# A change to a kernel

A Trainium2 kernel in Tile. Each change is traced through the code before it is run; then its result is given, and at the end why.

## The reference

~~~python
import numpy as np
import jax
import jax.numpy as jnp
def _softmax(x, axis=-1):
    return jax.nn.softmax(x, axis=axis)
def _gelu(x):
    return jax.nn.gelu(x, approximate=True)
def _silu(x):
    return jax.nn.silu(x)
def _sigmoid(x):
    return jax.nn.sigmoid(x)
def _layernorm(x, axis=-1, eps=1e-05):
    m = jnp.mean(x, axis=axis, keepdims=True)
    v = jnp.var(x, axis=axis, keepdims=True)
    return (x - m) / jnp.sqrt(v + eps)
def _scatter_add(tgt, idx, src, axis=0):
    return tgt.at[idx].add(src)
def _segment_sum(src, seg, n):
    return jax.ops.segment_sum(src, seg, n)
kernel_name = 'mk_gnn_ffn_d1_gnn_r8_ff7541'
def setup_inputs(seed: int=0):
    np.random.seed(seed)
    _w = jnp.asarray
    def _rec_inputs():
        import jax
        import jax.numpy as jnp
        _gk = jax.random.key(seed)
        x = -8.776e-05 + 1 * jax.random.normal(jax.random.fold_in(_gk, 1), (1250, 512), jnp.float32)
        _s = jax.random.randint(jax.random.fold_in(_gk, 2), (20000,), 0, 1250, jnp.int32)
        _d = jax.random.randint(jax.random.fold_in(_gk, 3), (20000,), 0, 1250, jnp.int32)
        _loop = jnp.arange(1250, dtype=jnp.int32)
        src = jnp.concatenate([_s, _d, _loop])
        dst = jnp.concatenate([_d, _s, _loop])
        _o = jnp.argsort(dst, stable=True)
        src = src[_o]
        dst = dst[_o]
        return (x, src, dst)
    x, src, dst = _rec_inputs()
    def _L0_gnn_setup():
        import jax, jax.numpy as jnp
        import numpy as np
        N, E, D = (1250, 20000, 512)
        def _graph_conv_max(x, src, dst, W_rel, b, W_root):
            agg = jax.ops.segment_max(x[src], dst, num_segments=N)
            agg = jnp.where(jnp.isfinite(agg), agg, 0.0)
            return agg @ W_rel.T + b + x @ W_root.T
        key = jax.random.key(seed)
        ks = jax.random.split(key, 8)
        x = jax.random.normal(ks[0], (N, D), dtype=jnp.float32)
        edge_index = jax.random.randint(ks[1], (2, E), 0, N, dtype=jnp.int64)
        s = 1.0 / np.sqrt(D)
        W1_rel = jax.random.uniform(ks[2], (D, D), jnp.float32, -s, s)
        b1 = jax.random.uniform(ks[3], (D,), jnp.float32, -s, s)
        W1_root = jax.random.uniform(ks[4], (D, D), jnp.float32, -s, s)
        W2_rel = jax.random.uniform(ks[5], (D, D), jnp.float32, -s, s)
        b2 = jax.random.uniform(ks[6], (D,), jnp.float32, -s, s)
        W2_root = jax.random.uniform(ks[7], (D, D), jnp.float32, -s, s)
        return {'x': x, 'edge_index': edge_index, 'W1_rel': W1_rel, 'b1': b1, 'W1_root': W1_root, 'W2_rel': W2_rel, 'b2': b2, 'W2_root': W2_root}
    _L0_gnn_all = _L0_gnn_setup()
    _L0_gnn_in = {k: v for k, v in _L0_gnn_all.items() if k in ('W1_rel', 'b1', 'W1_root', 'W2_rel', 'b2', 'W2_root')}
    del _L0_gnn_all
    def _L0_ffn_setup():
        import jax, jax.numpy as jnp
        import numpy as np
        B, T, D = (4, 1024, 512)
        E, F, CAP = (8, 256, 512)
        key = jax.random.key(seed)
        ks = jax.random.split(key, 6)
        s = 0.02
        return {'x': jax.random.normal(ks[0], (B, T, D), dtype=jnp.float32), 'Wr': jax.random.normal(ks[1], (D, E), dtype=jnp.float32) * s, 'W1': jax.random.normal(ks[2], (E, D, F), dtype=jnp.float32) * s, 'b1': jax.random.normal(ks[3], (E, F), dtype=jnp.float32) * s, 'W2': jax.random.normal(ks[4], (E, F, D), dtype=jnp.float32) * s, 'b2': jax.random.normal(ks[5], (E, D), dtype=jnp.float32) * s}
    _L0_ffn_all = _L0_ffn_setup()
    _L0_ffn_in = {k: v for k, v in _L0_ffn_all.items() if k in ('Wr', 'W1', 'b1', 'W2', 'b2')}
    del _L0_ffn_all
    return {'x': x, 'src': src, 'dst': dst, 'L0_gnn_W1_rel': _L0_gnn_in['W1_rel'], 'L0_gnn_b1': _L0_gnn_in['b1'], 'L0_gnn_W1_root': _L0_gnn_in['W1_root'], 'L0_gnn_W2_rel': _L0_gnn_in['W2_rel'], 'L0_gnn_b2': _L0_gnn_in['b2'], 'L0_gnn_W2_root': _L0_gnn_in['W2_root'], 'L0_ffn_Wr': _L0_ffn_in['Wr'], 'L0_ffn_W1': _L0_ffn_in['W1'], 'L0_ffn_b1': _L0_ffn_in['b1'], 'L0_ffn_W2': _L0_ffn_in['W2'], 'L0_ffn_b2': _L0_ffn_in['b2']}
def reference(x, src, dst, L0_gnn_W1_rel, L0_gnn_b1, L0_gnn_W1_root, L0_gnn_W2_rel, L0_gnn_b2, L0_gnn_W2_root, L0_ffn_Wr, L0_ffn_W1, L0_ffn_b1, L0_ffn_W2, L0_ffn_b2):
    import jax
    import jax.numpy as jnp
    def _L0_gnn_ref(x, edge_index, W1_rel, b1, W1_root, W2_rel, b2, W2_root):
        import jax, jax.numpy as jnp
        import numpy as np
        N, E, D = (1250, 20000, 512)
        def _graph_conv_max(x, src, dst, W_rel, b, W_root):
            agg = jax.ops.segment_max(x[src], dst, num_segments=N)
            agg = jnp.where(jnp.isfinite(agg), agg, 0.0)
            return agg @ W_rel.T + b + x @ W_root.T
        src, dst = (edge_index[0], edge_index[1])
        h = jax.nn.relu(_graph_conv_max(x, src, dst, W1_rel, b1, W1_root))
        h = jax.nn.relu(_graph_conv_max(h, src, dst, W2_rel, b2, W2_root))
        return h
    def _L0_ffn_ref(x, Wr, W1, b1, W2, b2):
        import jax, jax.numpy as jnp
        import numpy as np
        B, T, D = (4, 1024, 512)
        E, F, CAP = (8, 256, 512)
        Bb, Tt, Dd = x.shape
        N = Bb * Tt
        C = min(CAP, N)
        x_flat = x.reshape(N, Dd)
        logits = x_flat @ Wr
        probs = jax.nn.softmax(logits, axis=0)
        vals, idx = jax.lax.top_k(probs.T, C)
        selected = x_flat[idx]
        h = jax.nn.gelu(jnp.einsum('ecd,edf->ecf', selected, W1) + b1[:, None, :], approximate=False)
        out_e = jnp.einsum('ecf,efd->ecd', h, W2) + b2[:, None, :]
        weighted = vals[..., None] * out_e
        output = jnp.zeros_like(x_flat).at[idx.reshape(-1)].add(weighted.reshape(-1, Dd))
        return output.reshape(Bb, Tt, Dd)
    edge_index = jnp.stack([src, dst])
    x = x + _L0_gnn_ref(_layernorm(x, axis=-1), edge_index, L0_gnn_W1_rel, L0_gnn_b1, L0_gnn_W1_root, L0_gnn_W2_rel, L0_gnn_b2, L0_gnn_W2_root)
    x = x + _L0_ffn_ref(_layernorm(x, axis=-1)[None], L0_ffn_Wr, L0_ffn_W1, L0_ffn_b1, L0_ffn_W2, L0_ffn_b2)[0]
    return x
_drawn_inputs = setup_inputs
def setup_inputs(seed=0):
    import zlib
    import numpy as np
    out = dict(_drawn_inputs(seed))
    spreads = {}
    factors = {'L0_gnn_b1': 6.703,
     'L0_gnn_b2': 3.95,
     'L0_ffn_Wr': 8.0,
     'L0_ffn_W1': 8.0,
     'L0_ffn_b1': 64.0,
     'L0_ffn_W2': 8.0,
     'L0_ffn_b2': 64.0}
    for name, (base, spread) in spreads.items():
        noise = np.random.default_rng([zlib.crc32(name.encode()), seed]).standard_normal(out[name].shape)
        drawn = base * np.exp(spread * noise) if base else spread * noise
        out[name] = jnp.asarray(drawn.astype(out[name].dtype))
    for name, factor in factors.items():
        out[name] = (out[name] * factor).astype(out[name].dtype)
    return out
~~~

## The kernel

This version passes the check below. Parts that the changes do not touch are left out, as marked.

~~~python
from contextlib import ExitStack
import concourse.bass as bass
import concourse.tile as tile
from concourse import mybir
from concourse.bass import ds
from concourse.masks import make_identity
from concourse._compat import with_exitstack
F32 = mybir.dt.float32
I32 = mybir.dt.int32
BF16 = mybir.dt.bfloat16
AF = mybir.ActivationFunctionType
ALU = mybir.AluOpType
AX = mybir.AxisListType
PSUM = bass.MemoryType.PSUM
DRAM = bass.MemoryType.DRAM
P = 128
NEG = -3.0e38
NEGT = -1.0e30
# ... lines 19 to 28 left out
def fast_gnn(tc, ctx, sh, io, y_d):
    nc = tc.nc
    x, src, dst = io["x"], io["src"], io["dst"]
    ident, ones_row, ones_col = sh["ident"], sh["ones_row"], sh["ones_col"]
    TN, NT = sh["TN"], len(sh["rows"])
    N, D = x.shape
    KC = D // P
    LE = src.shape[1]
    NE = P * LE
    EPS = 1e-5
    BN, NB, BR = TN, NT, TN + 1
    C = NB * BR
# ... lines 41 to 46 stand in the diff
    G = 4
    FRW = max(w for w in range(64, 200) if NE % w == 0)
    NF = NE // FRW
    dram = ctx.enter_context(tc.tile_pool(name="fdram", bufs=1, space=DRAM))
    keep = ctx.enter_context(tc.tile_pool(name="fkeep", bufs=1))
    dve, act, pe, pool = (InOrder(tc, e) for e in (nc.vector, nc.scalar, nc.tensor, nc.gpsimd))
    key_d = dram.tile([1, NE + W], F32, name="key_d")
    table_d = [dram.tile([C + 2, D], F32, name=f"table{i}_d") for i in range(2)]
    root_d = [dram.tile([N, D], F32, name=f"root{i}_d") for i in range(2)]
    idx_d = dram.tile([NT, NR * TN], BF16, name="idx_d")
    rest_d = dram.tile([N, W], F32, name="rest_d")
    late_d = dram.tile([N, D], F32, name="ovf_d")
    acc = keep.tile([P, NT, D], F32, name="acc")
    ohs = keep.tile([P, NT, NR * TN], BF16, name="ohs")
    yT = ohs.rearrange("p t n -> p (t n)")[:, :2 * KC * N].bitcast(F32).rearrange("p (c n) -> p c n", c=KC)
    flag_i = keep.tile([1, 1], I32, name="flag_i")
    gctx = ctx.enter_context(ExitStack())
    gw = gctx.enter_context(tc.tile_pool(name="gw", bufs=1))
    gk = gctx.enter_context(tc.tile_pool(name="gwork", bufs=2))
    hp = gctx.enter_context(tc.tile_pool(name="hist", bufs=4))
    small = gctx.enter_context(tc.tile_pool(name="small", bufs=3))
    ps_t = gctx.enter_context(tc.tile_pool(name="ps_t", bufs=2, space=PSUM))
    ps_m = gctx.enter_context(tc.tile_pool(name="ps_m", bufs=2, space=PSUM))
    ps_q = gctx.enter_context(tc.tile_pool(name="ps_q", bufs=2, space=PSUM))
# ... lines 71 to 73 left out
    with nc.allow_non_contiguous_dma(reason="first of every row"):
        nc.sync.dma_start(fr_i, dst_q[:, 0:1].rearrange("q o -> o q"))
    scratch = hp.tile([P, G * D], F32, name="hb")
# ... lines 77 to 82 left out
    x_t = x.rearrange("(t p) d -> p t d", p=TN)
    for k, (t0, t1) in enumerate(((0, 3), (3, 6), (6, NT))):
        for p0, p1 in SPLIT:
# ... lines 86 to 91 stand in the diff
    q_i = gw.tile([P, NT], I32, name="q_i")
    first_i = gw.tile([P, NT], I32, name="first_i")
    slot_i = gw.tile([P, NT], I32, name="slot_i")
    nat_i = gw.tile([P, NT, K0], I32, name="nat_i")
    for whole in (q_i, first_i, slot_i, nat_i):
        pool.memset(whole, 0)
    iota_w = gw.tile([P, W], F32, name="iota_w")
    pool.iota(iota_w, pattern=[[1, W]], base=0, channel_multiplier=0,
              allow_small_or_imprecise_dtypes=True)
    bins = iota_w[:, :NBIN]
# ... lines 102 to 104 left out
    top_c = gw.tile([P, NB, R], F32, name="top_c")
    pool.iota(top_c, pattern=[[-BR, NB], [0, R]], base=C, channel_multiplier=0,
              allow_small_or_imprecise_dtypes=True)
# ... lines 108 to 118 stand in the diff
    pool.memset(last, 0.0)
    pool.memset(last[:, TN - 1:TN], 1.0)
    ones_b = gw.tile([P, TN], BF16, name="ones_b")
# ... lines 122 to 125 left out
                       pattern=[[1, TN]], channel_multiplier=-1)
    lim = gw.tile([P, NBIN], F32, name="lim")
# ... lines 128 to 155 stand in the diff
    fr_f = gw.tile([1, NF], F32, name="fr_f")
    dve.tensor_copy(fr_f, fr_i)
    pfr = ps_m.tile([P, D], F32, name="pm")
    pe.matmul(pfr[:TN, :NF], ones_row[:, :TN], fr_f, start=True, stop=True)
    dve.tensor_single_scalar(b_i, s_i, 1049, op=ALU.mult)
    dve.tensor_single_scalar(b_i, b_i, 17, op=ALU.logical_shift_right)
    dve.tensor_tensor(key, s_i, b_i, op=ALU.add)
    dve.tensor_scalar(key, key, -1.0, float(C), op0=ALU.mult, op1=ALU.add)
# ... lines 164 to 171 left out
    found = hp.tile([P, G * D], F32, name="hb").bitcast(I32)[:, :NT * FRW].rearrange(
# ... lines 173 to 183 left out
    dve.tensor_tensor(bad[:, 1:2], df[:, 0:1], plf, op=ALU.is_lt)
    nreal = gw.tile([P, 1], F32, name="nreal")
# ... lines 186 to 191 stand in the diff
        dve.bn_aggr(mvs[:TN, t, :], st[:TN])
    def spread(t0, t1):
        dve.tensor_scalar_add(rstd[:TN, t0:t1], mvs[:TN, t0:t1, 1], EPS)
# ... lines 195 to 203 stand in the diff
            pe.transpose(pt[:, c, :TN], rows[:, c * P:(c + 1) * P], ident[:TN, :TN])
# ... lines 205 to 217 stand in the diff
    def counted(t):
# ... lines 219 to 241 stand in the diff
        wins.append(win)
    pnx = ps_m.tile([P, D], F32, name="pm")
# ... lines 244 to 254 stand in the diff
    dve.tensor_scalar(pad[:TN], deg[:TN], 0.5, float(C), op0=ALU.is_lt, op1=ALU.add)
# ... lines 256 to 266 stand in the diff
        dve.scalar_tensor_tensor(keys[:TN], iota_w[:TN], deg[:TN, t:t + 1], wins[t][:TN],
                                 op0=ALU.is_lt, op1=ALU.mult)
        top = gk.tile([P, NB, 8], F32, name="top")
        for b in range(NB):
            cand = keys
            if b:
                cand = gk.tile([P, W], F32, name="cand")
                dve.scalar_tensor_tensor(cand[:TN], keys[:TN], float(C - BR * b), keys[:TN],
                                         op0=ALU.is_le, op1=ALU.mult)
            dve.max(top[:TN, b, :], cand[:TN])
        sel = gk.tile([P, NR], F32, name="sel")
        dve.tensor_max(sel[:TN].rearrange("p (b r) -> p b r", r=R), top[:TN, :, :R], none_c[:TN])
        loc = gk.tile([P, NR], F32, name="loc")
        dve.tensor_sub(loc[:TN], top_c[:TN].rearrange("p b r -> p (b r)"), sel[:TN])
        pt = ps_t.tile([P, KC, P], F32, name="pt")
        pe.transpose(pt[:NR, 0, :TN], loc[:TN], ident[:TN, :TN])
        lt = gk.tile([P, TN], BF16, name="lt")
        act.copy(lt[:NR, :], pt[:NR, 0, :TN])
        nc.sync.dma_start(idx_d[t:t + 1, :].rearrange("o (k n) -> (o k) n", n=TN), lt[:NR, :])
        nc.sync.dma_start(ohs[:BR, t, :], idx_d[t:t + 1, :].to_broadcast([BR, NR * TN]))
        cur = keys
        for k in list(range(0, NR - 8, 8)) + [NR - 8]:
            new = gk.tile([P, W], F32, name="new")
# ... lines 290 to 292 left out
        ov = gk.tile([P, 8], F32, name="ov")
        dve.max(ov[:TN], cur[:TN])
        dve.tensor_scalar(nat_i[:TN, t, :], ov[:TN, :K0], -1.0, pad[:TN, t:t + 1],
                          op0=ALU.mult, op1=ALU.add)
        dve.memset(ov[:, K0:], -1.0)
        dve.match_replace(out=rest[:TN, t, :], in_to_replace=ov[:TN], in_values=cur[:TN],
                          imm_value=0.0)
        dve.tensor_scalar(junk[:TN, :W], rest[:TN, t, :], 0.5, None, op0=ALU.is_gt, op1=ALU.add,
                          accum_out=left[:TN, t:t + 1])
# ... lines 302 to 350 stand in the diff
                      left[:TN].unsqueeze(2).to_broadcast([TN, NT, NBIN]), op=ALU.is_equal)
    cum = gw.tile([P, NT + 1, NBIN], BF16, name="cum")
# ... lines 353 to 358 stand in the diff
    nbt = NT * NBIN
    pe.matmul(pos[:TN, :nbt], lower_b[:TN, :], ohc[:TN].rearrange("p t k -> p (t k)"),
# ... lines 361 to 363 left out
    tot = gw.tile([P, NBIN], F32, name="tot")
    dve.tensor_copy(tot[:TN], ptot[:TN, :NBIN])
# ... lines 366 to 372 stand in the diff
    slot = gw.tile([P, NT], F32, name="slot")
    dve.reduce_sum(slot[:TN], at[:TN], axis=AX.X)
    dve.tensor_copy(slot_i[:TN], slot[:TN])
    puts = []
    for t in range(NT):
        put = pool.indirect_dma_start(
            out=rest_d[:, :], out_offset=bass.IndirectOffsetOnAxis(ap=slot_i[:TN, t:t + 1], axis=0),
            in_=rest[:TN, t, :], in_offset=None)
# ... lines 381 to 396 stand in the diff
        nk = -(-CAPS[i] // 8)
        ov = gk.tile([P, nk * 8], F32, name=f"lov{nk}")
        for k in range(nk):
            dve.max(ov[:TN, k * 8:k * 8 + 8], cur[:TN])
            if k + 1 < nk:
                new = gk.tile([P, W], F32, name="lnew")
                dve.match_replace(out=new[:TN], in_to_replace=ov[:TN, k * 8:k * 8 + 8],
                                  in_values=cur[:TN], imm_value=0.0)
                cur = new
# ... lines 406 to 544 stand in the diff
    nc = tc.nc
    x, src, dst = io["x"], io["src"], io["dst"]
    ident, ones_row, ones_col = sh["ident"], sh["ones_row"], sh["ones_col"]
    TN, rows = sh["TN"], sh["rows"]
    NT = len(rows)
    N, D = x.shape
    KC = D // P
    NP = NT * P
    LE = src.shape[1]
    NE = P * LE
    EPS = 1e-5
    G = 4
    keep = ctx.enter_context(tc.tile_pool(name="keep", bufs=1))
    dram = ctx.enter_context(tc.tile_pool(name="dram", bufs=1, space=DRAM))
    xs = keep.tile([P, NT, D], F32, name="xs")
    yT = keep.tile([P, KC, N], F32, name="yT")
    gctx = ctx.enter_context(ExitStack())
    keep = gctx.enter_context(tc.tile_pool(name="wkeep", bufs=1))
# ... lines 563 to 587 left out
    with tc.tile_pool(name="srt", bufs=1) as sp, tc.tile_pool(name="srt2", bufs=2) as sp2, \
            tc.tile_pool(name="srt_ps", bufs=1, space=PSUM) as pp:
# ... lines 590 to 622 left out
        pieces = [(c0, min(512, NP - c0)) for c0 in range(0, NP, 512)]
        dst_c = dst.rearrange("p j -> (p j)").rearrange("(c p) -> c p", p=P)
        src_c = src.rearrange("p j -> (p j)").rearrange("(c p) -> c p", p=P)
        def onehot(i):
# ... lines 627 to 630 left out
            oh = sp2.tile([P, NP], F32, name="oh")
# ... lines 632 to 638 left out
        with tc.For_i(0, n_trips, 1) as i:
            dc, oh = onehot(i)
# ... lines 641 to 644 left out
        with tc.For_i(0, n_trips, 1) as i:
            sc = sp2.tile([P, 1], I32, name="sc")
            nc.scalar.dma_start(sc, src_c[ds(i, 1), :].rearrange("o p -> p o"))
            dc, oh = onehot(i)
            tot = columns(oh, ones, "tot")
            ear = columns(oh, lower, "ear")
            at = sp2.tile([P, NP], F32, name="at")
# ... lines 652 to 663 left out
    with tc.tile_pool(name="seg", bufs=1) as sp, tc.tile_pool(name="seg2", bufs=2) as sp2, \
# ... lines 665 to 706 left out
        for t in range(NT):
# ... lines 708 to 711 left out
            row = sp2.tile([P, LE], F32, name="row")
# ... lines 713 to 722 left out
    ps_m = gctx.enter_context(tc.tile_pool(name="gps_m", bufs=3, space=PSUM))
    def normalized(t, dest):
        r = rows[t]
        st = small.tile([P, 6], F32, name="st")
# ... lines 727 to 742 left out
        weights = []
        for i, (rel, b, root) in enumerate(((io["w1_rel_t"], io["b1"], io["w1_root_t"]), (io["w2_rel_t"], io["b2"], io["w2_root_t"]))):
# ... lines 745 to 752 left out
        def root_part(layer, t):
            wroot, brow, _ = weights[layer]
            r = rows[t]
            pm = ps_m.tile([P, D], F32, name="pm")
            for c in range(KC):
                nc.tensor.matmul(pm[:r], yT[:, c, t * P:t * P + r], wroot[:, c, :],
                                 start=(c == 0), stop=False)
            nc.tensor.matmul(pm[:r], ones_row[:, :r], brow, start=False, stop=True)
            nc.scalar.copy(rootp[:r, t, :], pm[:r])
# ... lines 762 to 766 left out
                hb = hp.tile([P, G, D], F32, name="hb")
# ... lines 768 to 800 left out
        def conv(layer, t):
            flat = hist_d[layer].rearrange("p j d -> (p j) d")
            r = rows[t]
            ag = gk.tile([P, D], F32, name="ag", bufs=3)
            nc.gpsimd.indirect_dma_start(
                out=ag[:, :], out_offset=None, in_=flat,
                in_offset=bass.IndirectOffsetOnAxis(ap=end_i[:, t:t + 1], axis=0))
            nc.vector.tensor_scalar_mul(ag, ag, has[:, t:t + 1])
            agT = gk.tile([P, KC, P], F32, name="agT")
            transposed(t, ag, agT[:, :, :r])
            pm = ps_m.tile([P, D], F32, name="pm")
            for c in range(KC):
                nc.tensor.matmul(pm[:r], agT[:, c, :r], weights[layer][2][:, c, :],
                                 start=(c == 0), stop=(c == KC - 1))
            hs = gk.tile([P, D], F32, name="hs", bufs=3)
            nc.vector.tensor_add(hs[:r], pm[:r], rootp[:r, t, :])
            return hs
# ... lines 818 to 847 left out
def expert_choice(tc, ctx, sh, xs, yT, y_d, out):
    nc = tc.nc
    ident, node_tile, rows = sh["ident"], sh["TN"], sh["rows"]
    wr, fw1, fb1_t, fw2, fb2 = sh["wr"], sh["fw1"], sh["fb1_t"], sh["fw2"], sh["fb2"]
    E, D, F = fw1.shape
    N = out.shape[0]
    KC = D // P
    FC = F // P
    TN = node_tile
    NT = len(rows)
    CAP = min(512, N)
    R = P // E
# ... lines 860 to 867 left out
    ps_m = ctx.enter_context(tc.tile_pool(name="fps_m", bufs=3, space=PSUM))
# ... lines 869 to 884 left out
    for i, shift in enumerate((26, 22, 18, 14, 10, 6, 2, 0)):
# ... lines 886 to 903 left out
        pl = ps_m.tile([P, D], F32, name="pm")
# ... lines 905 to 920 left out
    def by_token(of, into, only=None):
# ... lines 922 to 938 left out
    rest = rp.tile([P, NT, E], F32, name="rest")
# ... lines 940 to 947 left out
    for i, shift in enumerate((26, 22, 18, 14, 10, 6, 2, 0)):
# ... lines 949 to 980 left out
        po = ps_m.tile([P, D], F32, name="pm")
# ... lines 982 to 984 left out
    at = rp.tile([P, NT, E], F32, name="at")
# ... lines 986 to 1002 left out
    def listed(e):
        pi = ps_x.tile([P, CC * 5], F32, name="pi")
        for t in range(NT):
            oh = rp2.tile([P, P], BF16, name="oh", bufs=4)
# ... lines 1007 to 1011 left out
        idx = rp2.tile([P, CC], I32, name="idx", bufs=3)
# ... lines 1013 to 1025 left out
    def expert(e, idx, val, ysel):
# ... lines 1027 to 1036 left out
        hT = rp2.tile([P, FC, CAP], F32, name="hT")
        for f in range(FC):
            ph = ps_m.tile([P, D], F32, name="pm")
# ... lines 1040 to 1042 left out
            nc.scalar.activation(hT[:, f, :], ph[:, :CAP], AF.Gelu,
                                 bias=fb1_s[:, e * FC + f:e * FC + f + 1])
        for c in range(CC):
            po = ps_m.tile([P, D], F32, name="pm")
# ... lines 1047 to 1088 left out
):
    nc = tc.nc
    N, D = x.shape
    io = {"x": x, "src": src, "dst": dst, "w1_rel_t": w1_rel_t, "b1": b1, "w1_root_t": w1_root_t,
          "w2_rel_t": w2_rel_t, "b2": b2, "w2_root_t": w2_root_t}
    const = ctx.enter_context(tc.tile_pool(name="const", bufs=1))
    dram = ctx.enter_context(tc.tile_pool(name="ydram", bufs=1, space=DRAM))
    y_d = [dram.tile([N, D], F32, name=f"y{i}_d") for i in range(2)]
    ident = const.tile([P, P], F32, name="ident")
    make_identity(nc, ident)
    ones_row = const.tile([1, P], F32, name="ones_row")
    nc.vector.memset(ones_row, 1.0)
    ones_col = const.tile([P, 1], F32, name="ones_col")
    nc.vector.memset(ones_col, 1.0)
    sh = {"ident": ident, "ones_row": ones_row, "ones_col": ones_col,
          "wr": wr, "fw1": fw1, "fb1_t": fb1_t, "fw2": fw2, "fb2": fb2}
    TN = 125
    assert N % TN == 0
    fast = dict(TN=TN, rows=[TN] * (N // TN))
    wide = dict(TN=P, rows=[min(P, N - t * P) for t in range((N + P - 1) // P)])
    flags = const.tile([1, 1], I32, name="flags")
    with ExitStack() as st:
        xs, yT, flag_i = fast_gnn(tc, st, {**sh, **fast}, io, y_d[0])
        nc.vector.tensor_copy(flags, flag_i)
        expert_choice(tc, st, {**sh, **fast}, xs, yT, y_d[0], out)
    n_again = nc.values_load(flags[0:1, 0:1], min_val=0, max_val=1)
    with tc.For_i(0, n_again, 1):
        with ExitStack() as st:
            xs, yT = general_gnn(tc, st, {**sh, **wide}, io, y_d[1])
            expert_choice(tc, st, {**sh, **wide}, xs, yT, y_d[1], out)
def kernel(**inputs):
    import numpy as np
    import concourse.bacc as bacc
    from concourse.bass_utils import run_bass_kernel_spmd as run
    a = {k: np.asarray(v) for k, v in inputs.items()}
    n, d = a["x"].shape
    n_edges = a["src"].shape[0]
# ... lines 1126 to 1131 left out
    e, f = a["L0_ffn_b1"].shape
    given = {
# ... lines 1134 to 1136 left out
        "w1_rel_t": flipped(a["L0_gnn_W1_rel"]),
# ... lines 1138 to 1150 left out
    for name, v in given.items():
        v = np.ascontiguousarray(v)
        arrays[f"in_{name}"] = v
        args.append(nc.dram_tensor(f"in_{name}", v.shape, mybir.dt.from_np(v.dtype), kind="ExternalInput").ap())
    args.append(nc.dram_tensor("out_0", (n, d), F32, kind="ExternalOutput").ap())
# ... lines 1156 to 1159 left out
~~~

## The check

Each version is built for the chip and then run in the instruction-level simulator with its race detector on. The run must end, and the outputs must be finite and agree with the reference within bounds. A version can fail by a data race, a semaphore race, a deadlock, NaN or inf, wrong values, a read of memory that it has not written, or a refusal by the build. The simulator fills memory that was never written with NaN and refuses most reads of bytes that still belong to an earlier tile. Tile gives a tile its slot at its first write; tiles of one tag take their slots in the order in which the code first writes them, while other ready work may be reordered; a deadlock over slots is found when the kernel is built.

## Change 1, to the kernel above

~~~diff
--- before.py
+++ after.py
@@ -41,6 +41,7 @@
     R = 2
     NR = NB * R
     K0 = 7
+    LINES = 8
     CAPS = (34, 15, 12, 11, 9, 8, 7, 5, 4, 2)
     W = 64
     NBIN = 40
@@ -86,6 +87,16 @@
             (nc.scalar if k % 2 else nc.sync).dma_start(acc[p0:p1, t0:t1, :], x_t[p0:p1, t0:t1, :])
     with nc.allow_non_contiguous_dma(reason="one column"):
         nc.scalar.dma_start(pl_i[1:P, :], dst[0:P - 1, LE - 1:LE])
+    lent = gw.tile([P, KC * D], F32, name="wrel", bufs=1)
+    taken = [0]
+    def borrowed(*shape):
+        size = 1
+        for n in shape:
+            size *= n
+        assert taken[0] + size <= KC * D
+        part = lent[:, taken[0]:taken[0] + size]
+        taken[0] += size
+        return part.rearrange("p (a b) -> p a b", b=shape[1]) if len(shape) > 1 else part
     node = gw.tile([P, NT], F32, name="node")
     pool.iota(node, pattern=[[TN, NT]], base=0, channel_multiplier=1,
               allow_small_or_imprecise_dtypes=True)
@@ -108,11 +119,11 @@
     none_c = gw.tile([P, NB, R], F32, name="none_c")
     pool.iota(none_c, pattern=[[-BR, NB], [0, R]], base=C - BN, channel_multiplier=0,
               allow_small_or_imprecise_dtypes=True)
-    after = gw.tile([P, TN], F32, name="after")
+    after = borrowed(TN)
     pool.memset(after, 1.0)
     pool.affine_select(out=after, in_=after, compare_op=ALU.is_equal, fill=0.0, base=-1,
                        pattern=[[-1, TN]], channel_multiplier=1)
-    wrap = gw.tile([P, TN], F32, name="wrap")
+    wrap = borrowed(TN)
     pool.memset(wrap, 0.0)
     pool.memset(wrap[0:1, TN - 1:TN], 1.0)
     last = gw.tile([P, TN], F32, name="last")
@@ -128,28 +139,35 @@
     pool.memset(lim, 1.0e9)
     for i in range(NT - 1, -1, -1):
         pool.memset(lim[:, CAPS[i]:CAPS[i] + 1], float(i * TN))
-    negrow = gk.tile([P, D], F32, name="line", bufs=9)[0:1, :]
+    negrow = gk.tile([P, D], F32, name="line", bufs=LINES)[0:1, :]
     pool.memset(negrow, NEGT)
-    zerorow = gk.tile([P, D], F32, name="line", bufs=9)[0:1, :]
+    zerorow = gk.tile([P, D], F32, name="line", bufs=LINES)[0:1, :]
     pool.memset(zerorow, 0.0)
-    xb = gw.tile([P, NT, D], F32, name="xb")
+    xh = gw.tile([P, NT, 3, D], BF16, name="xh")
+    negh = gk.tile([P, D], F32, name="line", bufs=LINES)[0:1, :].bitcast(BF16)
+    pool.memset(negh[:, :D], NEGT)
+    pool.memset(negh[:, D:], 0.0)
     nc.sync.dma_start(key_d[:, NE:], zerorow[:, :W])
-    nc.sync.dma_start(xb[BN:BR, :, :], negrow[:, :].unsqueeze(1).to_broadcast([1, NT, D]))
+    for k in range(3):
+        part = negh[:, :D] if k == 0 else negh[:, D:]
+        nc.sync.dma_start(xh[BN:BR, :, k, :], part.unsqueeze(1).to_broadcast([1, NT, D]))
     for tab in table_d:
         nc.sync.dma_start(tab[:C, :].rearrange("(b r) d -> r b d", r=BR)[BN:BR],
                           negrow[:, :].unsqueeze(1).to_broadcast([1, NT, D]))
         nc.sync.dma_start(tab[C:C + 1, :], negrow)
         nc.sync.dma_start(tab[C + 1:C + 2, :], zerorow)
-    weights = []
-    def load_weights(rel, b, root):
+    weights = [[None] * 3, [None] * 3]
+    def load_root(layer):
         wroot = gw.tile([P, KC, D], F32, name="wroot", bufs=1)
-        nc.sync.dma_start(wroot, root.rearrange("(c p) n -> p c n", p=P))
+        nc.sync.dma_start(wroot, io[f"w{layer + 1}_root_t"].rearrange("(c p) n -> p c n", p=P))
         brow = gw.tile([1, D], F32, name="brow", bufs=1)
-        nc.sync.dma_start(brow, b)
+        nc.sync.dma_start(brow, io[f"b{layer + 1}"])
+        weights[layer][:2] = wroot, brow
+    def load_rel(layer):
         wrel = gw.tile([P, KC, D], F32, name="wrel", bufs=1)
-        nc.sync.dma_start(wrel, rel.rearrange("(c p) n -> p c n", p=P))
-        weights.append((wroot, brow, wrel))
-    load_weights(io["w1_rel_t"], io["b1"], io["w1_root_t"])
+        nc.sync.dma_start(wrel, io[f"w{layer + 1}_rel_t"].rearrange("(c p) n -> p c n", p=P))
+        weights[layer][2] = wrel
+    load_root(0)
     def stored(dest, rows):
         for p0, p1 in SPLIT:
             nc.sync.dma_start(dest[p0:p1, :], rows[p0:p1])
@@ -186,6 +204,7 @@
     dve.tensor_scalar(jle, df, float(N) - 0.5, None, op0=ALU.is_lt, op1=ALU.add, accum_out=nreal)
     mvs = gw.tile([P, NT, 2], F32, name="mvs")
     rstd = gw.tile([P, NT], F32, name="rstd")
+    shift = gw.tile([P, NT], F32, name="shift")
     def moments(t):
         st = small.tile([P, 6], F32, name="st")
         dve.bn_stats(st[:TN], acc[:TN, t, :])
@@ -195,9 +214,22 @@
         act.activation(rstd[:TN, t0:t1], rstd[:TN, t0:t1], AF.Sqrt)
     def inverted(t0, t1):
         dve.reciprocal(rstd[:TN, t0:t1], rstd[:TN, t0:t1])
-    def normed(t, dest):
-        dve.tensor_scalar(dest, acc[:TN, t, :], mvs[:TN, t, 0:1], rstd[:TN, t:t + 1],
-                          op0=ALU.subtract, op1=ALU.mult)
+        dve.scalar_tensor_tensor(shift[:TN, t0:t1], mvs[:TN, t0:t1, 0], -1.0, rstd[:TN, t0:t1],
+                                 op0=ALU.mult, op1=ALU.mult)
+    def normed(t):
+        yn = gk.tile([P, D], F32, name="line", bufs=LINES)
+        act.activation(yn[:TN], acc[:TN, t, :], AF.Identity, bias=shift[:TN, t:t + 1],
+                       scale=rstd[:TN, t:t + 1])
+        return yn
+    def parts(t, row, sub):
+        act.copy(xh[:TN, t, 0, :], row[:TN])
+        yield
+        r1 = gk.tile([P, D], F32, name="line", bufs=LINES)
+        sub(r1[:TN], row[:TN], xh[:TN, t, 0, :])
+        act.copy(xh[:TN, t, 1, :], r1[:TN])
+        yield
+        sub(xh[:TN, t, 2, :], r1[:TN], xh[:TN, t, 1, :])
+        yield
     def turned(rows, dest):
         pt = ps_t.tile([P, KC, P], F32, name="pt")
         for c in range(KC):
@@ -205,13 +237,18 @@
         act.copy(dest, pt[:, :, :TN])
     def root_part(layer, t):
         wr, br, _ = weights[layer]
+        row = gk.tile([P, D], F32, name="line", bufs=LINES)
+        nc.sync.dma_start(row[:TN], table_d[layer][t * BR:t * BR + TN, :])
         hT = gk.tile([P, KC, TN], F32, name="turn", bufs=3)
-        turned(xb[:TN, t, :], hT)
+        turned(row[:TN], hT)
+        yield
         pm = ps_m.tile([P, D], F32, name="pm")
+        pe.matmul(pm[:TN], ones_row[:, :TN], br, start=True, stop=False)
+        yield
         for c in range(KC):
-            pe.matmul(pm[:TN], hT[:, c, :], wr[:, c, :], start=(c == 0), stop=False)
-        pe.matmul(pm[:TN], ones_row[:, :TN], br, start=False, stop=True)
-        rt = gk.tile([P, D], F32, name="line", bufs=9)
+            pe.matmul(pm[:TN], hT[:, c, :], wr[:, c, :], start=False, stop=(c == KC - 1))
+            yield
+        rt = gk.tile([P, D], F32, name="line", bufs=LINES)
         act.copy(rt[:TN], pm[:TN])
         nc.sync.dma_start(root_d[layer][t * TN:(t + 1) * TN, :], rt[:TN])
     cnt = gw.tile([P, NT], F32, name="cnt")
@@ -219,23 +256,28 @@
         dve.tensor_scalar(junk[:TN, :FRW], found[:TN, t, :], node[:TN, t:t + 1], None, op0=ALU.is_lt,
                           op1=ALU.add, accum_out=cnt[:TN, t:t + 1])
     half = NT // 2
+    split = {}
+    def begin_row(t):
+        row = normed(t)
+        stored(table_d[0][t * BR:t * BR + BN, :], row)
+        split[t] = parts(t, row, pool.tensor_sub)
+        next(split[t])
     for t in range(half):
         moments(t)
     spread(0, half)
-    for t in range(3):
-        counted(t)
     inverted(0, half)
-    for t in range(half):
-        normed(t, xb[:TN, t, :])
-        stored(table_d[0][t * BR:t * BR + BN, :], xb[:BN, t, :])
-    for t in range(3, NT):
+    for t in range(half, NT):
+        moments(t)
+    spread(half, NT)
+    inverted(half, NT)
+    for t in range(NT):
         counted(t)
     first = gw.tile([P, NT], F32, name="first")
     dve.scalar_tensor_tensor(first[:TN], q_f[:TN], float(FRW), cnt[:TN], op0=ALU.mult, op1=ALU.add)
     dve.tensor_copy(first_i[:TN], first[:TN])
     wins = []
     for t in range(NT):
-        win = gw.tile([P, W], F32, name=f"win{t}")
+        win = borrowed(W)
         pool.indirect_dma_start(
             out=win[:, :], out_offset=None, in_=key_d[:, :],
             in_offset=bass.IndirectOffsetOnAxis(ap=first_i[:, t:t + 1], axis=1))
@@ -244,11 +286,6 @@
     pe.matmul(pnx[:TN, :NT], after[:TN, :], first[:TN, :], start=True, stop=False)
     pe.matmul(pnx[:TN, :NT - 1], wrap[:TN, :], first[:TN, 1:NT], start=False, stop=False)
     pe.matmul(pnx[:TN, NT - 1:NT], last, nreal, start=False, stop=True)
-    for t in range(half):
-        root_part(0, t)
-    for t in range(half, NT):
-        moments(t)
-    spread(half, NT)
     deg = gw.tile([P, NT], F32, name="deg")
     dve.tensor_sub(deg[:TN], pnx[:TN, :NT], first[:TN])
     pad = gw.tile([P, NT], F32, name="pad")
@@ -256,11 +293,7 @@
     over = gw.tile([P, NT], F32, name="over")
     dve.tensor_single_scalar(over[:TN], deg[:TN], W + 0.5, op=ALU.is_gt)
     dve.reduce_sum(bad[:TN, 2:3], over[:TN], axis=AX.X)
-    inverted(half, NT)
-    for t in range(half, NT):
-        normed(t, xb[:TN, t, :])
-        stored(table_d[0][t * BR:t * BR + BN, :], xb[:BN, t, :])
-    rest = gw.tile([P, NT, W], F32, name="rest")
+    rest = borrowed(NT, W)
     left = gw.tile([P, NT], F32, name="left")
     def listed(t):
         keys = gk.tile([P, W], F32, name="keys")
@@ -302,49 +335,57 @@
     def onehots(t):
         ob = ohs[:BR, t, :]
         dve.tensor_scalar(ob, ob, iota_p[:BR], None, op0=ALU.is_equal)
-        pair = ob.rearrange("p (b r n) -> p b r n", r=R, n=TN)
-        dve.tensor_sub(pair[:, :, 1, :], pair[:, :, 1, :], pair[:, :, 0, :])
     def gathers(rows):
         hb = hp.tile([P, G * D], F32, name="hb").rearrange("p (g d) -> p g d", g=G)
-        for k, (table, idx) in enumerate(rows):
+        for k, (table, *idx) in enumerate(rows):
+            table, idx = (table, idx[0]) if len(idx) == 1 else (table_d[table], late_i[idx[0]][:, idx[1]:idx[1] + 1])
             pool.indirect_dma_start(
                 out=hb[:, k, :], out_offset=None, in_=table[:, :],
                 in_offset=bass.IndirectOffsetOnAxis(ap=idx, axis=0))
         return hb, len(rows)
-    def merged(hb_g, into, fresh):
+    def wide():
+        return gk.tile([P, 2, D], F32, name="wide", bufs=2)
+    def merged(hb_g, aw, fresh):
         hb, g = hb_g
+        if g == 4 and fresh:
+            dve.tensor_max(aw[:TN], hb[:TN, 0:2, :], hb[:TN, 2:4, :])
+            return
+        assert not fresh
         if g == 4:
             dve.tensor_max(hb[:TN, 0:2, :], hb[:TN, 0:2, :], hb[:TN, 2:4, :])
         if g == 3:
             dve.tensor_max(hb[:TN, 0, :], hb[:TN, 0, :], hb[:TN, 2, :])
-        if fresh and g == 1:
-            dve.tensor_copy(into, hb[:TN, 0, :])
-        elif fresh:
-            dve.tensor_max(into, hb[:TN, 0, :], hb[:TN, 1, :])
+        if g == 1:
+            dve.tensor_max(aw[:TN, 0, :], aw[:TN, 0, :], hb[:TN, 0, :])
         else:
-            if g > 1:
-                dve.tensor_max(hb[:TN, 0, :], hb[:TN, 0, :], hb[:TN, 1, :])
-            dve.tensor_max(into, into, hb[:TN, 0, :])
+            dve.tensor_max(aw[:TN], aw[:TN], hb[:TN, 0:2, :])
+    def folded(aw, into):
+        dve.tensor_max(into, aw[:TN, 0, :], aw[:TN, 1, :])
     def grouped(rows):
         return [rows[j:j + G] for j in range(0, len(rows), G)]
     def own(layer, t):
         return [(table_d[layer], nat_i[:, t, k:k + 1]) for k in range(K0)]
     def back(t):
         return [(late_d, slot_i[:, t:t + 1])]
-    EARLY = 4
+    EARLY = 6
+    KEPT = 2
     early = []
     for t in range(NT):
+        begin_row(t)
+        if t:
+            next(split[t - 1])
         listed(t)
-        if t < NT - half:
-            root_part(0, half + t)
-        if t < EARLY:
-            early.append([gathers(rows) for rows in grouped(own(0, t))])
-        if t in (5, 6):
-            onehots(t - 5)
-        if t in (6, 8):
-            e = (t - 6) // 2
-            for k, hb_g in enumerate(early[e]):
-                merged(hb_g, acc[:TN, e, :], k == 0)
+        if t:
+            next(split[t - 1])
+    for _ in range(2):
+        next(split[NT - 1])
+    for t in range(KEPT):
+        early.append([gathers(rows) for rows in grouped(own(0, t))])
+    def own_early(t, fetched):
+        aw = wide()
+        for k, hb_g in enumerate(fetched):
+            merged(hb_g, aw, k == 0)
+        folded(aw, acc[:TN, t, :])
     dve.tensor_scalar_min(left[:TN], left[:TN], float(NBIN - 1))
     ohc = gw.tile([P, NT, NBIN], BF16, name="ohc")
     dve.tensor_tensor(ohc[:TN], bins[:TN].unsqueeze(1).to_broadcast([TN, NT, NBIN]),
@@ -353,6 +394,7 @@
     dve.memset(cum[:, 0, :], 0.0)
     for t in range(NT):
         dve.tensor_add(cum[:TN, t + 1, :], cum[:TN, t, :], ohc[:TN, t, :])
+    onehots(0)
     ptot = ps_m.tile([P, D], F32, name="pm")
     pe.matmul(ptot[:TN, :NBIN], ones_b[:TN, :], cum[:TN, NT, :], start=True, stop=True)
     pos = ps_m.tile([P, D], F32, name="pm")
@@ -366,7 +408,7 @@
     more = gw.tile([P, NBIN], F32, name="more")
     dve.tensor_tensor_scan(more[:TN], tot[:TN], tot[:TN], 0.0, op0=ALU.add, op1=ALU.max)
     dve.tensor_scalar(more[:TN], more[:TN], -1.0, float(N), op0=ALU.mult, op1=ALU.add)
-    at = gw.tile([P, NT, NBIN], F32, name="at")
+    at = borrowed(NT, NBIN)
     dve.tensor_tensor(at[:TN], pos[:TN, :nbt].rearrange("p (t k) -> p t k", k=NBIN),
                       more[:TN].unsqueeze(1).to_broadcast([TN, NT, NBIN]), op=ALU.add)
     dve.tensor_mul(at[:TN], at[:TN], ohc[:TN])
@@ -381,16 +423,16 @@
         for other in puts:
             tc.declare_no_dep(put.ins, other, reason="distinct rows")
         puts.append(put.ins)
-    for e in range(2, EARLY):
-        for k, hb_g in enumerate(early[e]):
-            merged(hb_g, acc[:TN, e, :], k == 0)
+    for t in range(KEPT):
+        own_early(t, early[t])
+    onehots(1)
     dve.tensor_tensor(tot[:TN], more[:TN], lim[:TN], op=ALU.is_gt)
     dve.reduce_sum(bad[:TN, 3:4], tot[:TN], axis=AX.X)
     bads = gw.tile([P, 1], F32, name="bads")
     dve.tensor_add(bads, bad[:, 0:1], bad[:, 1:2])
     for k in (2, 3):
         dve.tensor_add(bads[:TN], bads[:TN], bad[:TN, k:k + 1])
-    late_i = []
+    late_i = {}
     def late_list(i):
         cur = gk.tile([P, W], F32, name="late")
         nc.sync.dma_start(cur[:TN], rest_d[i * TN:(i + 1) * TN, :])
@@ -406,139 +448,170 @@
         li = gw.tile([P, nk * 8], I32, name=f"late_i{i}")
         dve.memset(li[96:P], 0)
         dve.tensor_scalar(li[:TN], ov[:TN], -1.0, float(C), op0=ALU.mult, op1=ALU.add)
-        late_i.append(li)
+        late_i[i] = li
     def block_steps(with_own):
-        work = [(t, b) for t in range(NT) for b in range(NB)]
-        ups, pqs, ohf = {}, {}, None
-        def begun(t, b):
-            nonlocal ohf
-            if b % 2 == 0:
-                ohf = gk.tile([P, 2 * R, TN], F32, name="ohf", bufs=3)
-                act.copy(ohf[:BR].rearrange("p k n -> p (k n)"),
-                         ohs[:BR, t, b * R * TN:(b + 2) * R * TN])
-            pd = ps_m.tile([P, D], F32, name="pm")
-            pe.matmul(pd[:TN], ohf[:BR, (b % 2) * R + 1, :], xb[:BR, b, :], start=True, stop=True)
-            up = gk.tile([P, D], F32, name="up", bufs=3)
-            act.activation(up[:TN], pd[:TN], AF.Relu)
-            ups[t, b] = (up, ohf)
-        def ended(t, b):
-            up, oh = ups.pop((t, b))
-            if b % 2 == 0:
-                pqs[t] = ps_q.tile([P, 2, D], F32, name="pq")
-            pq = pqs[t]
-            pe.matmul(pq[:TN, b % 2, :], oh[:BR, (b % 2) * R, :], xb[:BR, b, :], start=True, stop=False)
-            pe.matmul(pq[:TN, b % 2, :], ident[:TN, :TN], up[:TN], start=False, stop=True)
-            return pq
-        begun(*work[0])
-        for n, (t, b) in enumerate(work):
-            if n + 1 < len(work):
-                begun(*work[n + 1])
-            pq = ended(t, b)
-            if b % 2 == 0:
+        for t in range(NT):
+            for b in range(NB):
+                pq = ps_q.tile([P, R, D], F32, name="pq")
+                for r in range(R):
+                    oh = ohs[:BR, t, (b * R + r) * TN:(b * R + r + 1) * TN]
+                    for k in range(3):
+                        pe.matmul(pq[:TN, r, :], oh, xh[:BR, b, k, :], start=(k == 0), stop=(k == 2))
+                yield
+                if b == 0:
+                    acc2 = gk.tile([P, R, D], F32, name="acc2", bufs=2)
+                    act.copy(acc2[:TN], pq[:TN])
+                else:
+                    dve.tensor_max(acc2[:TN], acc2[:TN], pq[:TN])
+                if b == NB - 1:
+                    if t in with_own:
+                        folded(acc2, acc2[:TN, 0, :])
+                        dve.tensor_max(acc[:TN, t, :], acc[:TN, t, :], acc2[:TN, 0, :])
+                    else:
+                        folded(acc2, acc[:TN, t, :])
+                yield
+    def in_turn(pieces):
+        for piece in pieces:
+            yield from piece
+    def first_phase(layer, lead, groups, lists):
+        blocks = block_steps(set(range(0 if layer else KEPT)))
+        roots = in_turn([root_part(layer, t) for t in range(NT)])
+        n_steps, done = NT * NB, 0
+        for n, (rows, i, fresh, whole) in enumerate(groups):
+            due = lead + (n_steps - lead) * n // len(groups)
+            if i is not None and fresh:
+                for k in (i, i + 1):
+                    if k < NT and k not in lists:
+                        late_list(k)
+                        lists.add(k)
+            hb_g = gathers(rows)
+            while done < due:
+                if layer == 0 and done % NB == 4 and done // NB + 2 < NT:
+                    onehots(done // NB + 2)
+                next(blocks)
+                next(roots, None)
+                next(blocks)
+                done += 1
+            if fresh:
+                aw = wide()
+            if len(rows) < 4 and fresh:
+                dve.tensor_max(aw[:TN, 0, :], hb_g[0][:TN, 0, :], hb_g[0][:TN, 1, :])
+                assert len(rows) == 2
+                whole(aw, False)
                 continue
-            if b == 1:
-                acc2 = gk.tile([P, 2, D], F32, name="acc2", bufs=1)
-                act.copy(acc2[:TN], pq[:TN])
-            else:
-                dve.tensor_max(acc2[:TN], acc2[:TN], pq[:TN])
-            if b == NB - 1:
-                if t in with_own:
-                    dve.tensor_max(acc2[:TN, 0, :], acc2[:TN, 0, :], acc2[:TN, 1, :])
-                    dve.tensor_max(acc[:TN, t, :], acc[:TN, t, :], acc2[:TN, 0, :])
-                else:
-                    dve.tensor_max(acc[:TN, t, :], acc2[:TN, 0, :], acc2[:TN, 1, :])
-            yield
-    def conv(layer, t, rl, xt, finish):
+            merged(hb_g, aw, fresh)
+            if whole:
+                whole(aw, True)
+        while done < n_steps:
+            next(blocks)
+            next(roots, None)
+            next(blocks)
+            done += 1
+        for _ in roots:
+            pass
+    def joined(aw, t):
+        folded(aw, aw[:TN, 0, :])
+        dve.tensor_max(acc[:TN, t, :], acc[:TN, t, :], aw[:TN, 0, :])
+    def own_groups(layer, tiles):
+        groups = []
+        for t in tiles:
+            parts_ = grouped(own(layer, t))
+            for k, rows in enumerate(parts_):
+                whole = (lambda aw, both, t=t: joined(aw, t)) if k + 1 == len(parts_) else None
+                groups.append((rows, None, k == 0, whole))
+        return groups
+    def late_groups(layer):
+        groups = []
+        def kept(aw, both, i):
+            if both:
+                folded(aw, aw[:TN, 0, :])
+            stored(late_d[i * TN:(i + 1) * TN, :], aw[:, 0, :])
+        for i in range(NT):
+            parts_ = [[(layer, i, k) for k in range(CAPS[i])][j:j + G] for j in range(0, CAPS[i], G)]
+            for k, rows in enumerate(parts_):
+                whole = (lambda aw, both, i=i: kept(aw, both, i)) if k + 1 == len(parts_) else None
+                groups.append((rows, i, k == 0, whole))
+        return groups
+    def conv(layer, t):
         agT = gk.tile([P, KC, TN], F32, name="turn", bufs=3)
         turned(acc[:TN, t, :], agT)
+        rl = gk.tile([P, D], F32, name="line", bufs=LINES)
+        nc.sync.dma_start(rl[:TN], root_d[layer][t * TN:(t + 1) * TN, :])
         pm = ps_m.tile([P, D], F32, name="pm")
         pe.matmul(pm[:TN], ident[:TN, :TN], rl[:TN], start=True, stop=False)
         for c in range(KC):
             pe.matmul(pm[:TN], agT[:, c, :], weights[layer][2][:, c, :], start=False, stop=(c == KC - 1))
-        finish(t, pm, xt)
-    def aggregate(layer, blocks, done, groups, finish, beside):
-        for n, (rows, into, fresh, store) in enumerate(groups):
-            hb_g = gathers(rows)
-            due = (n + 1) * NT * NB // 2 // len(groups)
-            while done < due:
-                next(blocks)
-                done += 1
-            if n % 3 == 2 and beside:
-                beside.pop(0)()
-            if into is None:
-                if fresh:
-                    ao = gk.tile([P, D], F32, name="line", bufs=9)
-                merged(hb_g, ao[:TN], fresh)
-                if store is not None:
-                    stored(store, ao)
-            else:
-                merged(hb_g, into, fresh)
-        while beside:
-            beside.pop(0)()
-        order = list(range(EARLY, NT))
-        for t in range(EARLY):
-            order.insert(2 * t + 1, t)
-        waiting = None
-        for t in order:
-            rl = gk.tile([P, D], F32, name="line", bufs=9)
-            nc.sync.dma_start(rl[:TN], root_d[layer][t * TN:(t + 1) * TN, :])
-            xt = None
-            if layer == 1:
-                xt = gk.tile([P, D], F32, name="line", bufs=9)
-                nc.sync.dma_start(xt[:TN], x[t * TN:(t + 1) * TN, :])
-            fetched = [gathers(rows) for rows in grouped((own(layer, t) if t >= EARLY else []) + back(t))]
-            if waiting:
-                conv(layer, *waiting, finish)
-            for hb_g in fetched:
-                merged(hb_g, acc[:TN, t, :], False)
-            waiting = (t, rl, xt)
-        conv(layer, *waiting, finish)
-    def early_groups(layer):
-        return [(rows, acc[:TN, t, :], k == 0, None)
-                for t in range(EARLY) for k, rows in enumerate(grouped(own(layer, t)))]
-    def late_groups(layer):
-        groups = []
-        for i in range(NT):
-            parts = grouped([(table_d[layer], late_i[i][:, k:k + 1]) for k in range(CAPS[i])])
-            for k, rows in enumerate(parts):
-                store = late_d[i * TN:(i + 1) * TN, :] if k + 1 == len(parts) else None
-                groups.append((rows, None, k == 0, store))
-        return groups
-    def hidden(t, pm, xt):
-        act.activation(xb[:TN, t, :], pm[:TN], AF.Relu)
-        stored(table_d[1][t * BR:t * BR + BN, :], xb[:BN, t, :])
-    unfinished = []
-    def residual(t, pm, xt):
-        finished()
+        return pm
+    def hidden(t):
+        pm = conv(0, t)
+        row = gk.tile([P, D], F32, name="line", bufs=LINES)
+        act.activation(row[:TN], pm[:TN], AF.Relu)
+        stored(table_d[1][t * BR:t * BR + BN, :], row)
+        yield from parts(t, row, dve.tensor_sub)
+    def residual(t):
+        xt = gk.tile([P, D], F32, name="line", bufs=LINES)
+        nc.sync.dma_start(xt[:TN], x[t * TN:(t + 1) * TN, :])
+        pm = conv(1, t)
+        yield
         dve.scalar_tensor_tensor(acc[:TN, t, :], pm[:TN], 0.0, xt[:TN], op0=ALU.max, op1=ALU.add)
         moments(t)
         spread(t, t + 1)
-        unfinished.append(t)
-    def finished():
-        while unfinished:
-            t = unfinished.pop()
-            inverted(t, t + 1)
-            yn = gk.tile([P, D], F32, name="line", bufs=9)
-            normed(t, yn[:TN])
-            stored(y_d[t * TN:(t + 1) * TN, :], yn)
-            turned(yn[:TN], yT[:, :, t * TN:(t + 1) * TN])
-    for t in range(2, 4):
-        onehots(t)
-    blocks = block_steps(set(range(EARLY)))
-    AHEAD = 4
-    for _ in range(AHEAD):
-        next(blocks)
-    for i in range(NT):
-        late_list(i)
+        yield
+        inverted(t, t + 1)
+        yn = normed(t)
+        stored(y_d[t * TN:(t + 1) * TN, :], yn)
+        turned(yn[:TN], yT[:, :, t * TN:(t + 1) * TN])
+        yield
+    def second_phase(layer, finish):
+        going = []
+        def on():
+            for g in list(going):
+                if next(g, True):
+                    going.remove(g)
+        def own_rest(t):
+            aw = wide()
+            for k, rows in enumerate(grouped(own(layer, t))):
+                merged(gathers(rows), aw, k == 0)
+            joined(aw, t)
+        def backs(tiles):
+            hb, _ = gathers([(late_d, slot_i[:, t:t + 1]) for t in tiles])
+            for k, t in enumerate(tiles):
+                dve.tensor_max(acc[:TN, t, :], acc[:TN, t, :], hb[:TN, k, :])
+        def ended(t):
+            on()
+            g = finish(t)
+            next(g)
+            going.append(g)
+        order = list(range(EARLY, NT))
+        own_rest(order[0])
+        backs((0, 1, 2, 3))
+        for t in (0, 1):
+            ended(t)
+        own_rest(order[1])
+        for t in (2, 3):
+            ended(t)
+        backs((4, 5, 6, 7))
+        for t in (4, 5):
+            ended(t)
+        own_rest(order[2])
+        for t in (6, 7):
+            ended(t)
+        own_rest(order[3])
+        backs((8, 9))
+        for t in (8, 9):
+            ended(t)
+        while going:
+            on()
     pbad = ps_m.tile([P, D], F32, name="pm")
     pe.matmul(pbad[:1, :1], bads, ones_col, start=True, stop=True)
     dve.tensor_scalar(flag_i, pbad[:1, :1], 1.0, None, op0=ALU.min)
-    aggregate(0, blocks, AHEAD, late_groups(0), hidden,
-              [lambda t=t: onehots(t) for t in range(4, NT)])
-    load_weights(io["w2_rel_t"], io["b2"], io["w2_root_t"])
-    aggregate(1, block_steps(set(range(EARLY))), 0, early_groups(1) + late_groups(1), residual,
-              [lambda t=t: root_part(1, t) for t in range(NT)])
-    finished()
+    load_rel(0)
+    first_phase(0, 6, late_groups(0) + own_groups(0, range(KEPT, EARLY)), set())
+    load_root(1)
+    second_phase(0, hidden)
+    load_rel(1)
+    first_phase(1, 12, late_groups(1) + own_groups(1, range(EARLY)), set(range(NT)))
+    second_phase(1, residual)
     gctx.close()
     return acc, yT, flag_i
 def general_gnn(tc, ctx, sh, io, y_d):
~~~

### Trace

1. Hunks in order.
 - `LINES = 8`: a "line" slot count.
 - `lent`, tag "wrel", plus `borrowed`: `after`, `wrap`, wins, `rest` and `at` become slices of it.
 - `xb` becomes bf16 `xh` [P,NT,3,D]; pad rows come from `negh`.
 - `load_weights` splits into `load_root` and `load_rel`.
 - `normed` moves to ScalarE with `shift`; `parts` is new.
 - `root_part` becomes a generator that reads `table_d`.
 - Startup is reordered.
 - `onehots` loses its difference; `gathers`, `merged`, `wide` and `folded` change.
 - `block_steps` issues three bf16 matmuls per rank.
 - `first_phase` and `second_phase` replace `aggregate`; `hidden` and `residual` become generators.

2. Does `borrowed` overflow? The sizes are 125 + 125 + 10·64 + 10·64 + 10·40 = 1930, against KC·D = 2048. The assertion holds and the slices are disjoint. `wins` are full-partition gather destinations with contiguous 64-element runs, and `after` and `wrap` are memset before the `pnx` matmuls read them.

3. "wrel" has `bufs=1`. Can `load_rel(0)` overwrite or deadlock on `lent`? Its last readers are `listed` (wins, `rest`), the `at` reduction and the `puts` from `rest`. All are written before `load_rel(0)`, and `late_list` reads `rest_d` in DRAM. The new tile waits for the release, which depends on every accessor, and none of those needs `wrel`. `declare_no_dep` removes only put-to-put edges. `load_rel(1)` follows every layer 0 `conv`.

4. Is the bf16 split faithful, and is each byte written? `act.copy(xh[:TN, t, 0, :], row)` takes 8 significant bits, `r1` holds the remainder, the next copy 8 more, and the last subtraction the rest. That covers fp32's 24 bits. Partition 125 gets NEGT, 0, 0 by DMA, since `negh` is a 1024-element bf16 view whose halves are both memset. Contraction runs over BR = 126 partitions, all written. Zeros times −1e30 stay finite. Both operands are bf16 and the output is fp32 PSUM.

5. Do the two ranks share a bank? `pq` is [P,2,512] fp32, so rank r owns its own 2 KiB bank, with `start` at k=0 and `stop` at k=2. PSUM totals 2 + 2 + 2·2 = 8 banks, as before. `dve.tensor_max(acc2, acc2, pq)` has a single PSUM input, which the Trainium skill's PSUM page requires. `root_part` keeps a `pm` group open between block matmuls, but in another bank, so its bits are not cleared.

6. Are the split generators advanced correctly? `begin_row(0)` runs the first copy. At t=1, `next(split[0])` makes `r1` and copy 1, then `listed(1)`, then the last subtraction. At t=9 row 8 is finished, and two further nexts finish row 9. The third yield prevents StopIteration. All precede the first `block_steps` call. GpSimd touches only SBUF here.

7. Early gathers: KEPT=2 times two groups makes four "hb" tiles, and `hist` has four slots. `scratch` and `found` belong to earlier work. `own_early` merges them before any fifth gather. A three-row group uses slots 0, 1 and 2 only, so slot 3 is not read.

8. Group arithmetic: CAPS give 9+4+3+3+3+2+2+2+1+1 = 30 late groups. i=0 ends with two rows, using `hb[:TN, 0:2]`; i=1 ends with three, folding slot 2 into 0; i=7 ends with one. i=8 is a single group of four and folds in `kept`. i=9 is two fresh rows, handled separately with `both` False. Each fresh `i` builds lists i and i+1 before `gathers` indexes `late_i`; layer 1 reuses them.

9. Can a block's plain write to `acc` erase a joined own result? In layer 0, t≥2 ends by `folded(acc2, acc[:TN, t, :])`. There are 38 groups, and own tile 2 joins at n=31, due = 6 + 94·31//38 = 82, past its step 30. Tile 5 joins at n=37, due 97, past 60. Tiles 0 and 1 are in `with_own`. In layer 1 there are 42 groups; tile 0 joins at n=31, due = 12 + 88·31//42 = 76, past 10, and tile 5 at due 97. The suspicion fails by these counts.

10. One-hots: `onehots(0)` and `onehots(1)` come before the phase. At done=4 `onehots(2)` is issued, while its block starts at step 20; done=74 issues tile 9. Each work step uses two `next(blocks)`, 200 in all, exactly the yields. Roots give 60 yields and finish within 100 tries, and the final loop drains them, so `root_d` is complete before `conv`.

11. Second phase: tile 6 gets its own rows, then backs 0–3 and ends 0,1; tile 7, ends 2,3; backs 4–7, ends 4,5; tile 8, ends 6,7; tile 9, backs 8,9, ends both. Every tile has block, own and late parts before `finish`. `late_d` has had all ten stores. `next(g, True)` gives None while running and True at the end, so `going` empties. `residual` reads its `pm` at the next `on()`, before the following `conv`, so two slots suffice.

12. Can the eight lines jam? In `hidden` the live ones are row t, `r1` of t−1 and `rl`; in `residual`, `xt`, `rl` and `yn`. Every holder's last reader is issued before eight later first writes. `wide` has one user at a time. The `yT` alias over `ohs` is written only in `second_phase(1)`, after the last block matmul read.

13. Space: xb→xh +10240, borrowed slices −7720, line −2048, `up` −6144, `ohf` −6000, `acc2` +4096, `wide` +8192, `shift` +40. Net growth is about 656 bytes. Adding the visible pools gives roughly 205,000 bytes, against about 208 KiB. Left-out tiles prevent an exact sum.

14. Numerics: `shift = -mean·rstd`, then ScalarE computes `scale·x + bias`, one fused rounding by the skill's ScalarE page. The difference from `(x-m)*rstd` is at fp32 rounding level, and a top-k flip is improbable.

15. Weighing: no step ends in a failure. The riskiest new access is the `wrel` load over the bytes of `lent`, closed by `load_rel(0)` coming after the last reader under the same one-slot tag. The plain `acc` write is closed by the `due` counts. The remaining doubt is unseen space and left-out lines. The forecast is a pass.

Verdict before the run: it passes the check (chance of passing: 80 in 100).

### Result

The version passed the check. It also gave the right result on a Trainium2 chip.

## Why change 1 passed

A near version gave wrong values:

~~~text
output 0 (1250, 512): relative error 1.152e-01 (under 2e-2 is asked for); farthest at (785, 244): 7.91993522644043 for 10.07514762878418
~~~

From that version to this one:

~~~diff
--- before.py
+++ after.py
@@ -475,5 +475,5 @@
             yield from piece
     def first_phase(layer, lead, groups, lists):
-        blocks = block_steps(set(range(EARLY)))
+        blocks = block_steps(set(range(0 if layer else KEPT)))
         roots = in_turn([root_part(layer, t) for t in range(NT)])
         n_steps, done = NT * NB, 0
@@ -510,4 +510,7 @@
         for _ in roots:
             pass
+    def joined(aw, t):
+        folded(aw, aw[:TN, 0, :])
+        dve.tensor_max(acc[:TN, t, :], acc[:TN, t, :], aw[:TN, 0, :])
     def own_groups(layer, tiles):
         groups = []
@@ -515,5 +518,5 @@
             parts_ = grouped(own(layer, t))
             for k, rows in enumerate(parts_):
-                whole = (lambda aw, both, t=t: folded(aw, acc[:TN, t, :])) if k + 1 == len(parts_) else None
+                whole = (lambda aw, both, t=t: joined(aw, t)) if k + 1 == len(parts_) else None
                 groups.append((rows, None, k == 0, whole))
         return groups
@@ -570,6 +573,5 @@
             for k, rows in enumerate(grouped(own(layer, t))):
                 merged(gathers(rows), aw, k == 0)
-            folded(aw, aw[:TN, 0, :])
-            dve.tensor_max(acc[:TN, t, :], acc[:TN, t, :], aw[:TN, 0, :])
+            joined(aw, t)
         def backs(tiles):
             hb, _ = gathers([(late_d, slot_i[:, t:t + 1]) for t in tiles])
@@ -1183,4 +1185,9 @@
         nc.vector.tensor_copy(flags, flag_i)
         expert_choice(tc, st, {**sh, **fast}, xs, yT, y_d[0], out)
+    n_again = nc.values_load(flags[0:1, 0:1], min_val=0, max_val=1)
+    with tc.For_i(0, n_again, 1):
+        with ExitStack() as st:
+            xs, yT = general_gnn(tc, st, {**sh, **wide}, io, y_d[1])
+            expert_choice(tc, st, {**sh, **wide}, xs, yT, y_d[1], out)
 def kernel(**inputs):
     import numpy as np
~~~

The riskiest place is `acc[:TN, t, :]`, which collects block maxima and own-row maxima at different times. In `first_phase` the own rows of a tile arrive long after its blocks: tile 2 in layer 0 at done 82 against block end 30, tile 0 in layer 1 at done 76 against 10. Correctness needs the first writer to overwrite and the later one to combine. Here `block_steps(set(range(0 if layer else KEPT)))` makes blocks overwrite except for layer 0 tiles 0 and 1, whose own maxima `own_early` already stored; `joined` then takes the maximum.

The near version used `set(range(EARLY))` and `folded(aw, acc[:TN, t, :])`. Blocks were combined with stale `acc` contents, and then the own result overwrote both. Layer 0 tiles 2 to 5 and layer 1 tiles 0 to 5 lost their block maxima. That is finite, ordered and wrong, matching the relative error 1.152e-01. The farthest row, 785, lies in tile 6, so it was likely reached through layer 1 gathers of damaged hidden rows or through expert routing; no run isolates that path. The deciding rule comes from the code: a later contribution to a running maximum must combine. The message confirms only wrong values. The near version also lacked the `n_again` loop around `general_gnn`, which the repair adds; that loop reruns the work only when `flag_i` is set, and the overwrite above is wrong without it.

The trace in hindsight. Step 9 decided it: it asked whether a block's plain write to `acc` can erase a joined own result. Its counts recompute: 38 groups give 6 + 94·31//38 = 82 and 97; 42 groups give 12 + 88·31//42 = 76 and 97. Step 9 leaves unstated that layer 1's `with_own` is empty, which its counts require. The growth of 656 bytes in step 13 also recounts, but its "roughly 205,000 bytes" rests on left-out tiles; the pass settles that the kernel fits. Step 14's "improbable" top-k flip was a guess; the check and the chip run show agreement for these inputs only. Step 12's slot claim is settled for this build by the pass.

To carry over. When a change moves the contributions to a running maximum in time, list every writer that contributes to that maximum, per accumulator tile and layer, in issue order, and check that only the first of them overwrites and every later one combines.
